# A change to a kernel

A Trainium2 kernel in raw Bass. Each change is traced through the code before it is run; then its result is given, and at the end why.

## The kernel

This version passes the check below. Parts that the changes do not touch are left out, as marked.

~~~python
from contextlib import ExitStack
import concourse.bass as bass
from concourse import mybir
F32 = mybir.dt.float32
F32R = mybir.dt.float32r
ALU = mybir.AluOpType
ACT = mybir.ActivationFunctionType
AX_X = mybir.AxisListType.X
P = 128
EPS = 1e-5
def cross_attention(nc, x, ctx, w_text, b_text, w_audio, b_audio, w_out, b_out,
                    g1, beta1, g2, beta2, g_out, beta_out, out):
    B, L, D = x.shape
    _, S, DA = ctx.shape
# ... lines 15 to 17 left out
    assert D == H == 4 * P and DA % P == 0 and S < P
# ... lines 19 to 22 left out
    BS = B * S
    KEYS = [(at, min(P, BS - at)) for at in range(0, BS, P)]
    SW = S + 3
    SC = S + 2
    NX = S + 1
    X_AT, X_ROW = 16, D + 96
    SC_AT = X_AT + D + 1
    HALF = SW + D // 2
    ROW_W = 2 * HALF
    B_AT = 512 - HALF
# ... lines 33 to 35 left out
    LIN_A, ROOT_A, SCORE_A, NX_A = A_AT, A_AT + 1, A_AT + 2, A_AT + 2 + S
    KEPT = 1.0 - 2.0 ** -12
    with ExitStack() as stack:
        f32 = lambda ap: ap.bitcast(F32)
        def sb(name, shape, dt=F32):
            return stack.enter_context(nc.sbuf_tensor(name, shape, dt))
        def sem(name):
            return stack.enter_context(nc.semaphore(name))
        psT = stack.enter_context(nc.psum_tensor("psT", [P, 512], F32))
        psY = stack.enter_context(nc.psum_tensor("psY", [P, T, 1024], F32))
        psE = stack.enter_context(nc.psum_tensor("psE", [P, 512], F32))
        psO = stack.enter_context(nc.psum_tensor("psO", [P, 512], F32))
        psD = stack.enter_context(nc.psum_tensor("psD", [P, 512], F32))
        B_BANK = (psY[:, 0, 0:512], psY[:, 1, 0:512])
        A_BANK = (psY[:, 0, 512:1024], psY[:, 1, 512:1024])
        ident = sb("ident", [P, P])
# ... lines 52 to 55 left out
        score_d = psD[:, 0:BS].rearrange("p (b s) -> p b s", b=B)
        floor = psD[:, BS:BS + 2 * T]
# ... lines 58 to 62 left out
        x_hi = sb("x_hi", [P, 2, T, D], F32R)
# ... lines 64 to 69 left out
        logits = sb("logits", [P, 2, T, S])
        neg_max = sb("neg_max", [P, B, T])
        S_A = P - S
        S_B = S - S_A
        prob = psD[:, BS + 2 * T:BS + 2 * T + T * S].rearrange("p (t s) -> p t s", t=T)
        parts = sb("parts", [P, T, 2 * S], F32R)
# ... lines 76 to 90 left out
        bo_rows = sb("bo_rows", [P, H])
        mask = sb("mask", [P, P])
        half = sb("half", [P, KD])
        gram_diag = sb("gram_diag", [P, KD])
        gram_kept = sb("gram_kept", [P, KD], F32R)
        gram_left = sb("gram_left", [P, KD])
        root = sb("root", [P, KD])
# ... lines 98 to 105 stand in the diff
        wa = sb("wa", [P, KA, H])
        cxT = sb("cxT", [P, KA, BS])
        vT = sb("vT", [P, KH, BS])
        vT_hi = sb("vT_hi", [P, KH, BS], F32R)
        vT_lo = sb("vT_lo", [P, KH, BS], F32R)
        kg_hi = sb("kg_hi", [P, KH, BS], F32R)
        kg_lo = sb("kg_lo", [P, KH, BS], F32R)
# ... lines 113 to 115 left out
        krstd = sb("krstd", [P, 4])
        room = [zs[:].rearrange("p b t h -> p (b t h)"), hid[:].rearrange("p c t h -> p (c t h)")]
        used = [0, 0]
        def borrow(where, n):
            used[where] += n
            assert used[where] <= room[where].shape[1]
            return room[where][:, used[where] - n:used[where]]
        values = borrow(0, B * H)
# ... lines 124 to 130 stand in the diff
        mean_r = kg_hi[:, 0, 0:P]
        ones = borrow(1, P)
        ones_r, diag_hi, diag_lo = kg_lo[:, 0, 0:P], kg_lo[:, 1, :], kg_lo[:, 2, :]
        kT_hi, kT_lo = vT_hi, vT_lo
        assert len(KEYS) <= KA
        vb_hi = wa[:, 0:len(KEYS), :].bitcast(F32R)
        wt = xs_rows[:, 0:2, :, X_AT:X_AT + D].rearrange("p b t d -> p (b t) d")
        wo = xs_rows[:, 2:4, :, X_AT:X_AT + D].rearrange("p b t d -> p (b t) d")
        assert KH * D == B * H
        assert KH == B
        spare_hi = x_hi[:, 1].rearrange("p t d -> p (t d)")
# ... lines 142 to 148 stand in the diff
        wo_loaded = [sem(f"wo_loaded{n}") for n in range(2)]
        ctx_loaded, vec_loaded = sem("ctx_loaded"), sem("vec_loaded")
        bt_loaded, bo_loaded = sem("bt_loaded"), sem("bo_loaded")
# ... lines 152 to 157 stand in the diff
        wc_ready, wtT_psum = sem("wc_ready"), sem("wtT_psum")
        wtT_hi_ready, wtT_lo_ready, lin_ready = sem("wtT_hi_ready"), sem("wtT_lo_ready"), sem("lin_ready")
        bc_ready, cd_cols_ready, pick_ready = sem("bc_ready"), sem("cd_cols_ready"), sem("pick_ready")
        cd_parts_ready, kT_hi_ready, kT_lo_ready = sem("cd_parts_ready"), sem("kT_hi_ready"), sem("kT_lo_ready")
        cd_hi_ready = sem("cd_hi_ready")
        cd_rows_psum, cd_rows_ready = sem("cd_rows_psum"), sem("cd_rows_ready")
        g_psum, g_hi, g_lo = sem("g_psum"), sem("g_hi"), sem("g_lo")
        mean_psum, kc_ready, ksq_ready, kvar_psum = sem("mean_psum"), sem("kc_ready"), sem("ksq_ready"), sem("kvar_psum")
        ksqsum_ready, diag_ready, krows_psum = sem("ksqsum_ready"), sem("diag_ready"), sem("krows_psum")
# ... lines 167 to 175 left out
        root_cols_ready, root_psum, root_rows_ready = sem("root_cols_ready"), sem("root_psum"), sem("root_rows_ready")
# ... lines 177 to 179 left out
        W_BANK = (psT[:], B_BANK[0], psD[:], psO[:])
        V_BANK = (A_BANK[0], A_BANK[1], B_BANK[1], psE[:])
        VAL_BANK = (psT[:], B_BANK[0], A_BANK[1])
        KSQ = (kSq0, A_BANK[1][:, 0:BS], B_BANK[1][:, 0:BS], psE[:, 0:BS])
        M_BANK = (psO[:], A_BANK[0], B_BANK[0], A_BANK[1])
        C_BANK, D_BANK = psE[:], psD[:]
        TURNED = (B_BANK[1][:, 0:P], B_BANK[1][:, P:3 * P], psE[:, 0:3 * P], psD[:])
        ROOT_BANK = psD[:]
# ... lines 188 to 197 left out
        inv_ready, probT_psum = sem("inv_ready"), sem("probT_psum")
# ... lines 199 to 205 left out
        SUM_P = {(LAST - 1, 0): psO[:], (LAST - 1, 1): A_BANK[0], (LAST, 0): A_BANK[1], (LAST, 1): B_BANK[1]}
# ... lines 207 to 211 left out
        PLACES = ((True, val_a, 0, 0, S), (True, val_a, S, 0, S_A), (True, val_b, 0, S_A, S), (False, val_b, S_B, 0, S))
        def segments(n):
            at, w = KEYS[n]
            for q in range(B):
                for high, dst, row, first, last in PLACES:
                    lo, hi = max(q * S + first, at), min(q * S + last, at + w)
                    if lo < hi:
                        yield high, dst, q, row + lo - q * S - first, lo - at, hi - lo
        SEGMENTS = [sum(1 for n in range(len(KEYS)) for seg in segments(n) if seg[2] == q) for q in range(B)]
# ... lines 221 to 240 left out
        def _(sp):
# ... lines 242 to 251 left out
            def copy_gram(k):
                sp.wait_ge(gram_ready, k + 1)
                one = f32(proj[:, 0:1, k, SW:SW + D])
                sp.dma_start(f32(proj[:, 1:B, k, SW:SW + D]), one.to_broadcast([P, B - 1, D])).then_inc(t_copied, 16)
            def body(b, i, live):
# ... lines 257 to 271 left out
                if isinstance(i, int) and (i, b) == (0, B - 1):
                    for k in range(KD):
                        copy_gram(k)
                    sp.wait_ge(val_psum, len(KEYS))
                    for n in range(len(KEYS)):
                        sp.wait_ge(val_hi_ready, n + 1)
                        sp.wait_ge(val_lo_ready, n + 1)
                        for high, dst, q, row, at, w in segments(n):
                            src = f32(vb_hi) if high else vbuf
                            sp.dma_start(f32(dst[row:row + w, q, :]), src[at:at + w, n, :]).then_inc(val_placed[q], 16)
# ... lines 282 to 312 left out
        def _(pool):
            nc.gpsimd.memset(ident[:], 1.0).then_inc(pool_own, 1)
            nc.gpsimd.memset(mean_of, 1.0 / H).then_inc(ones_ready, 1)
            nc.gpsimd.memset(ones, 1.0).then_inc(ones_ready, 1)
            nc.gpsimd.memset(neg_half[:], -0.5).then_inc(pool_own, 1)
            pool.wait_ge(pool_own, 1)
            nc.gpsimd.affine_select(out=ident[:], in_=ident[:], compare_op=ALU.is_equal, fill=0.0, base=0,
                                    pattern=[[-1, P]], channel_multiplier=1).then_inc(ident_ready, 1)
            nc.gpsimd.memset(score_c[:], 0.0).then_inc(extras_ready, 1)
            nc.gpsimd.memset(stat[:], 1.0).then_inc(extras_ready, 1)
            nc.gpsimd.memset(xs_rows[:, :, :, X_AT - 1:X_AT], 1.0).then_inc(extras_ready, 1)
# ... lines 324 to 329 stand in the diff
            pool.wait_ge(pool_own, 3 + 2 * KD)
            nc.gpsimd.affine_select(out=mask[:], in_=mask[:], compare_op=ALU.is_gt, fill=0.5, base=0,
                                    pattern=[[1, P]], channel_multiplier=-1).then_inc(pool_own, 1)
            nc.gpsimd.memset(f32(proj[:, :, :, NX_A:NX_A + 1]), -1.0 / D).then_inc(extras_ready, 1)
# ... lines 334 to 339 stand in the diff
            def out_lo(k):
                pool.wait_ge(wo_hi_ready, k + 1)
                nc.gpsimd.tensor_tensor(wo_lo[:, k, :], wo[:, k, :], f32(wo_hi[:, k, :]), ALU.subtract).then_inc(wo_ready, 1)
            for k in range(KH):
                out_lo(k)
            def triangle(k):
                pool.wait_ge(pool_own, 5 + 2 * KD)
                pool.wait_ge(g_lo, k + 1)
                nc.gpsimd.tensor_tensor(rest[k][:, 0:P], f32(rest[k][:, 0:P]), mask[:], ALU.mult).then_inc(mask_ready, 1)
                at = SW + k * P
                nc.gpsimd.tensor_tensor(upper[:, k, :], f32(proj[:, 0, k, at:at + P]), mask[:], ALU.mult).then_inc(upper_ready, 1)
# ... lines 351 to 355 left out
            nc.gpsimd.tensor_tensor(krstd[:, 0:3], kvar[:, 0:3], neg_half[:, 0:3], ALU.pow).then_inc(krstd_ready, 1)
            def every_batch(cols):
                return cols.rearrange("p (a k) -> p a k", a=1).to_broadcast([P, B, KD])
# ... lines 359 to 362 left out
            nc.gpsimd.tensor_tensor(proj[:, :, :, LIN_B], every_batch(lin[:]), f32(proj[:, :, :, LIN_A]), ALU.subtract).then_inc(lin_lo_ready, 1)
            for k in range(KD):
                pool.wait_ge(turned_ready, k + 1)
                at = SW + k * P
                nc.gpsimd.tensor_tensor(proj[:, 0, k, at:at + P], f32(proj[:, 0, k, at:at + P]), f32(upper[:, k, :]), ALU.add).then_inc(gram_ready, 1)
            pool.wait_ge(gs_loaded, 32)
            nc.gpsimd.tensor_scalar(gain[:], gain[:], float(H) ** 0.5, 0.0, ALU.mult, ALU.add).then_inc(gain_ready, 1)
            pool.wait_ge(gain_ready, 1)
            def gain_of(b, i, t, lag):
                q = (b - lag) % B
                wait_if_positive(pool, z_ready, T, i, T * (b - lag) + t + 1)
                nc.gpsimd.tensor_tensor(zs[:, q, t, :], zs[:, q, t, :], gain[:], ALU.mult).then_inc(zg_ready, 1)
            def shift_of(b, i, t, lag):
                q = (b - lag) % B
                wait_if_positive(pool, zg_ready, T, i, T * (b - lag) + t + 1)
                nc.gpsimd.tensor_tensor(zs[:, q, t, :], zs[:, q, t, :], shift[:], ALU.add).then_inc(out_ready, 1)
            def body(b, i, live):
# ... lines 380 to 382 left out
                if live(4):
                    q = (b - 4) % B
                    wait_if_positive(pool, rstd_ready, 1, i, b - 1)
                    nc.gpsimd.tensor_tensor(shift2[:, q, :], sc[:, q, :, NX], rstd[:, b, T:2 * T], ALU.mult).then_inc(shift2_ready, 1)
# ... lines 387 to 392 left out
            def inverse_root(n, q, at, w):
                pool.wait_ge(stat_ready, n)
                nc.gpsimd.tensor_tensor(rstd[:, q, at:at + w], stat_eps[:, q, at:at + w], neg_half[:, 0:w], ALU.pow).then_inc(rstd_ready, 1)
            def mean_shift(n, j):
                pool.wait_ge(rstd_ready, n)
                nc.gpsimd.tensor_tensor(shift2[:, j % B, :], sc[:, j % B, :, NX], rstd[:, j % B, T:2 * T], ALU.mult).then_inc(shift2_ready, 1)
            def late_gain(j, t):
                pool.wait_ge(z_ready, T * j + t + 1)
                nc.gpsimd.tensor_tensor(zs[:, j % B, t, :], zs[:, j % B, t, :], gain[:], ALU.mult).then_inc(zg_ready, 1)
            def late_shift(j, t):
                pool.wait_ge(zg_ready, T * j + t + 1)
                nc.gpsimd.tensor_tensor(zs[:, j % B, t, :], zs[:, j % B, t, :], shift[:], ALU.add).then_inc(out_ready, 1)
# ... lines 405 to 423 left out
        def _(act):
# ... lines 425 to 427 left out
            nc.scalar.activation(waste_act[:, 0, 0:1], mean_of[:, 0:1], ACT.Exp).then_inc(act_own, 1)
            def load_row(row, v, loaded):
                act.dma_start(row[:], v.rearrange("(a h) -> a h", a=1).to_broadcast([P, H])).then_inc(loaded, 16)
            def text_sum(n, k):
                act.wait_ge(wt_loaded[k], 16)
                act.wait_ge(act_own, n + 1)
                nc.scalar.activation(waste_act[:, 0, :], wt[:, k, :], ACT.Copy, scale=-1.0 / H,
                                     accum_out=sums[:, k:k + 1]).then_inc(act_own, 1)
            def audio(k):
                act.wait_ge(vT_psum, k + 1)
                for dst, made in ((vT, vT_ready), (vT_hi, vT_hi_ready)):
                    nc.scalar.activation(dst[:, k, :], V_BANK[k][:, 0:BS], ACT.Identity,
                                         bias=vec_cols[:, 3 * KH + k:3 * KH + k + 1]).then_inc(made, 1)
            nc.scalar.activation(mean_r, mean_of, ACT.Copy).then_inc(mean_r_ready, 1)
            act.wait_ge(ones_ready, 2)
            nc.scalar.activation(ones_r, ones, ACT.Copy).then_inc(mean_r_ready, 1)
            def out_hi(n):
                act.wait_ge(wo_loaded[n], 16)
                for k in (2 * n, 2 * n + 1):
                    nc.scalar.activation(wo_hi[:, k, :], wo[:, k, :], ACT.Copy).then_inc(wo_hi_ready, 1)
# ... lines 448 to 454 left out
            for k in range(KH):
                act.wait_ge(wtT_psum, k + 1)
                nc.scalar.activation(wtT_hi[:, k, :], W_BANK[k], ACT.Copy).then_inc(wtT_hi_ready, 1)
            for k in range(KA):
                act.wait_ge(cxT_psum, k + 1)
                nc.scalar.activation(cxT[:, k, :], V_BANK[k][:, 0:BS], ACT.Copy).then_inc(cxT_ready, 1)
            act.wait_ge(gram_sq_ready, 1)
            gram_square(KD - 1)
            def t_hi(k):
                act.wait_ge(g_psum, k + 1)
                nc.scalar.activation(proj[:, 0, k, SW + k * P:SW + D], W_BANK[k][:, 0:D - k * P], ACT.Copy, scale=2.0).then_inc(g_hi, 1)
            act.wait_ge(vec_ready, 1)
            audio(0)
# ... lines 468 to 475 stand in the diff
            load_row(bo_rows, b_out, bo_loaded)
            load_row(gain, g_out, gs_loaded)
            load_row(shift, beta_out, gs_loaded)
            t_hi(0)
            t_hi(1)
            for k in range(KH):
                act.wait_ge(kc_ready, k + 1)
                act.wait_ge(vT_hi_ready, KH)
                nc.scalar.activation(KSQ[k], kT[:, k, :], ACT.Square).then_inc(ksq_ready, 1)
            for k in range(2, KD):
                t_hi(k)
            for k, bank in enumerate((0, 0, 1, 2)):
                act.wait_ge(turned_psum, bank + 1)
                act.wait_ge(upper_ready, k + 1)
                nc.scalar.activation(proj[:, 0, k, SW:SW + (k + 1) * P], TURNED[k], ACT.Copy).then_inc(turned_ready, 1)
            def value_hi(n):
                w = KEYS[n][1]
                act.wait_ge(vmean_ready, n + 1)
                nc.scalar.activation(vb_hi[0:w, n, :], vbuf[0:w, n, :], ACT.Identity, bias=vmean[0:w, 1, n:n + 1]).then_inc(val_hi_ready, 1)
            for k in range(KH):
# ... lines 496 to 498 left out
                if k >= 1:
                    act.wait_ge(kT_ready, k)
                    nc.scalar.activation(kg_hi[:, k - 1, :], kT[:, k - 1, :], ACT.Copy, scale=g1s[:, k - 1:k]).then_inc(kg_hi_ready, 1)
            act.wait_ge(kT_ready, KH)
            nc.scalar.activation(kg_hi[:, KH - 1, :], kT[:, KH - 1, :], ACT.Copy, scale=g1s[:, KH - 1:KH]).then_inc(kg_hi_ready, 1)
            def hi_part(b, i, t):
                wait_if_positive(act, xT_psum, T, i, T * b + t + 1)
                wait_if_positive(act, proj_psum, T, i, T * (b - 2) + t + 1)
                nc.scalar.activation(x_hi[:, b % 2, t, :], psT[:], ACT.Copy).then_inc(x_hi_ready, 1)
            def score_hi(k):
                act.wait_ge(m_psum, k + 1)
                nc.scalar.activation(proj[:, :, k, SCORE_A:SCORE_A + S],
                                     M_BANK[k][:, 0:BS].rearrange("p (b s) -> p b s", b=B), ACT.Copy).then_inc(m_hi, 1)
            def keys_hi(k):
                act.wait_ge(kT_ready, k + 1)
                act.wait_ge(val_psum, len(KEYS))
                nc.scalar.activation(kT_hi[:, k, :], kT[:, k, :], ACT.Copy).then_inc(kT_hi_ready, 1)
            hi_part(0, 0, 0)
            value_hi(0)
            for k in range(KH):
                keys_hi(k)
            value_hi(1)
            score_hi(0)
            score_hi(1)
            hi_part(0, 0, 1)
# ... lines 524 to 530 stand in the diff
                wait_if_positive(act, hid_ready, T, i, T * (b - 3) + t + 1)
                wait_if_positive(act, sq_ready, T, i, T * (b - 4) + t + 1)
                nc.scalar.activation(waste_act[:, t, :], hid[:, (b - 3) % 2, t, :], ACT.Square,
                                     bias=sc[:, q, t, NX:NX + 1],
                                     accum_out=stat[:, (b + 1) % B, T + t:T + t + 1]).then_inc(sq_ready, 1)
            def normalise(b, i, t, lag=4):
                q = (b - lag) % B
                wait_if_positive(act, shift2_ready, 1, i, b - lag + 1)
# ... lines 539 to 541 left out
                nc.scalar.activation(zs[:, q, t, :], hid[:, q % 2, t, :], ACT.Identity,
                                     bias=shift2[:, q, t:t + 1], scale=rstd[:, q, T + t:T + t + 1]).then_inc(z_ready, 1)
# ... lines 544 to 551 left out
            def prob_round(b, i):
                wait_if_positive(act, prob_ready, T, i, T * (b - 2) + T)
                wait_if_positive(act, probT_psum, 1, i, b - 2)
                nc.scalar.activation(parts[:, :, S_B:S_B + S], prob, ACT.Copy).then_inc(prob_hi_ready, 1)
            def parts_out(b, i):
                wait_if_positive(act, probT_psum, 1, i, b - 1)
                wait_if_positive(act, mix_psum, T, i, T * (b - 4) + T)
                nc.scalar.activation(parts_t[:, b % 2, :, :, :].rearrange("p t h r -> p (t h r)"), psE[:], ACT.Copy).then_inc(parts_t_ready, 1)
# ... lines 560 to 577 left out
            def params(where, row, freed, count, made):
                act.wait_ge(freed, count)
                nc.scalar.activation(where, row[:], ACT.Copy).then_inc(made, 1)
            written_out(body)
            END = STEPS // B
            def sum_weight(j, t):
                act.wait_ge(prob_ready, T * j + t + 1)
                nc.scalar.activation(weight(j, t), ident[:], ACT.Copy, scale=prob_sum[:, j % B, t:t + 1]).then_inc(weight_ready, 1)
# ... lines 586 to 591 left out
            def last_round(t):
                act.wait_ge(prob_ready, T * LAST + t + 1)
                act.wait_ge(probT_psum, LAST)
                nc.scalar.activation(parts[:, t, S_B:S_B + S], prob[:, t, :], ACT.Copy).then_inc(prob_hi_ready, 1)
            def last_parts_out(t):
                act.wait_ge(probT_psum, LAST + t + 1)
                act.wait_ge(mix_psum, T * (LAST - 1))
                nc.scalar.activation(parts_t[:, LAST % 2, t, :, :].rearrange("p h r -> p (h r)"),
                                     psE[:, 2 * t * P:2 * (t + 1) * P], ACT.Copy).then_inc(parts_t_ready, 1)
# ... lines 601 to 632 left out
        def _(dve):
# ... lines 634 to 638 left out
            def centre_text(n):
# ... lines 640 to 642 left out
                link(nc.vector.tensor_scalar(sums[:, k:k + 1], sums[:, 8 + k:9 + k], -1.0 / H, None, ALU.mult))
                nc.vector.tensor_scalar(wt[:, k, :], wt[:, k, :], sums[:, k:k + 1], None, ALU.add).then_inc(wc_ready, 1)
                dve.wait_ge(act_own, n + 2)
                nc.vector.tensor_scalar(wt[:, k + 1, :], wt[:, k + 1, :], sums[:, k + 1:k + 2], None, ALU.add).then_inc(wc_ready, 1)
# ... lines 647 to 649 left out
            nc.vector.tensor_copy(vec_cols[:], psE[:, 0:len(VECS) * KH]).then_inc(vec_ready, 1)
            for k in range(KH):
                dve.wait_ge(wtT_hi_ready, k + 1)
                nc.vector.tensor_tensor(wtT_lo[:, k, :], W_BANK[k], f32(wtT_hi[:, k, :]), ALU.subtract).then_inc(wtT_lo_ready, 1)
            for k in (1, 2):
                nc.vector.tensor_tensor_reduce(out=waste_dve[:, k, 0:H], in0=wt[:, k, :], in1=wt[:, k, :], scale=1.0, scalar=0.0,
                                               op0=ALU.mult, op1=ALU.add, accum_out=gram_diag[:, k:k + 1]).then_inc(gram_dot_ready, 1)
            dve.wait_ge(gram_sq_ready, 2)
            dve.wait_ge(gram_dot_ready, 2)
            nc.vector.tensor_scalar(gram_kept[:], gram_diag[:], KEPT, None, ALU.mult).then_inc(kept_ready, 1)
            dve.wait_ge(kept_ready, 1)
            nc.vector.tensor_tensor(gram_left[:], gram_diag[:], f32(gram_kept[:]), ALU.subtract).then_inc(left_ready, 1)
# ... lines 662 to 665 left out
            link(nc.vector.tensor_scalar(sums[:, 5:6], sums[:, 4:5], -1.0 / H, None, ALU.mult))
            nc.vector.tensor_scalar(bt_rows[:], bt_rows[:], sums[:, 5:6], None, ALU.add).then_inc(bc_ready, 1)
            def t_lo(k):
                dve.wait_ge(g_hi, k + 1)
                nc.vector.scalar_tensor_tensor(rest[k], W_BANK[k][:, 0:D - k * P], 2.0, f32(proj[:, 0, k, SW + k * P:SW + D]),
                                               ALU.mult, ALU.subtract).then_inc(g_lo, 1)
            dve.wait_ge(vec_ready, 1)
            nc.vector.scalar_tensor_tensor(cd_cols[:, :, 0], vec_cols[:, 5 * KH:6 * KH], sums[:, 5:6], g1s, ALU.add, ALU.mult).then_inc(cd_cols_ready, 1)
            nc.vector.tensor_scalar(cd_cols[:, :, 1], vec_cols[:, 4 * KH:5 * KH], SCALE, None, ALU.mult).then_inc(cd_cols_ready, 1)
# ... lines 675 to 677 left out
            nc.vector.tensor_tensor(cd_parts[:, :, 2:4], cd_cols[:], f32(cd_parts[:, :, 0:2]), ALU.subtract).then_inc(cd_parts_ready, 1)
            def linear(k):
                nc.vector.tensor_tensor_reduce(out=waste_dve[:, k, 0:H], in0=wt[:, k, :], in1=bt_rows[:], scale=2.0, scalar=0.0,
                                               op0=ALU.mult, op1=ALU.add, accum_out=lin[:, k:k + 1]).then_inc(lin_ready, 1)
            def keys_lo(k):
                dve.wait_ge(vT_hi_ready, k + 1)
                nc.vector.scalar_tensor_tensor(vT_lo[:, k, :], V_BANK[k][:, 0:BS], vec_cols[:, 3 * KH + k:3 * KH + k + 1],
                                               f32(vT_hi[:, k, :]), ALU.add, ALU.subtract).then_inc(vT_lo_ready, 1)
# ... lines 686 to 696 left out
            def lo_part(b, i, t):
                wait_if_positive(dve, x_hi_ready, T, i, T * b + t + 1)
                nc.vector.tensor_tensor(x_lo[:, b % 2, t, :], psT[:], f32(x_hi[:, b % 2, t, :]),
                                        ALU.subtract).then_inc(x_lo_ready, 1)
            dve.wait_ge(mean_psum, 1)
            for k in range(KH):
                nc.vector.tensor_tensor(kT[:, k, :], vT[:, k, :], A_BANK[0][:, 0:BS], ALU.subtract).then_inc(kc_ready, 1)
            for k in range(1, KH):
# ... lines 705 to 711 stand in the diff
            dve.wait_ge(kvar_psum, 1)
            for n, (at, w) in enumerate(KEYS):
                last = nc.vector.tensor_scalar(kvar[0:w, n:n + 1], A_BANK[1][0:w, n:n + 1], EPS, None, ALU.add)
            last.then_inc(kvar_ready, 1)
# ... lines 716 to 726 stand in the diff
                nc.vector.tensor_tensor_reduce(out=vbuf[0:w, n, :], in0=VAL_BANK[n][0:w, :], in1=bo_rows[0:w, :], scale=1.0, scalar=0.0,
                                               op0=ALU.add, op1=ALU.add, accum_out=vmean[0:w, 0, n:n + 1]).then_inc(val_ready, 1)
                dve.wait_ge(val_ready, n + 1)
                nc.vector.tensor_scalar(vmean[0:w, 1, n:n + 1], vmean[0:w, 0, n:n + 1], -1.0 / H, None, ALU.mult).then_inc(vmean_ready, 1)
            def value_lo(n):
                w = KEYS[n][1]
                dve.wait_ge(val_hi_ready, n + 1)
                nc.vector.scalar_tensor_tensor(vbuf[0:w, n, :].bitcast(F32R), vbuf[0:w, n, :], vmean[0:w, 1, n:n + 1],
                                               f32(vb_hi[0:w, n, :]), ALU.add, ALU.subtract).then_inc(val_lo_ready, 1)
# ... lines 736 to 738 left out
            for k in range(KH):
                nc.vector.scalar_tensor_tensor(kT[:, k, :], kT[:, k, :], vec_cols[:, KH + k:KH + k + 1], A_BANK[0][:, 0:BS],
                                               ALU.mult, ALU.mult).then_inc(kn_ready, 1)
            for k in range(KH):
                dve.wait_ge(kg_hi_ready, k + 1)
                nc.vector.scalar_tensor_tensor(kg_lo[:, k, :], kT[:, k, :], g1s[:, k:k + 1], f32(kg_hi[:, k, :]),
                                               ALU.mult, ALU.subtract).then_inc(kg_lo_ready, 1)
            def score_lo(k):
                dve.wait_ge(m_hi, k + 1)
                nc.vector.tensor_tensor(proj[:, :, k, SCORE_B:SCORE_B + S], M_BANK[k][:, 0:BS].rearrange("p (b s) -> p b s", b=B),
                                        f32(proj[:, :, k, SCORE_A:SCORE_A + S]), ALU.subtract).then_inc(m_lo, 1)
            def keys_rest(k):
                dve.wait_ge(kT_hi_ready, k + 1)
                nc.vector.tensor_tensor(kT_lo[:, k, :], kT[:, k, :], f32(kT_hi[:, k, :]), ALU.subtract).then_inc(kT_lo_ready, 1)
# ... lines 753 to 760 stand in the diff
            for k in range(KH):
                keys_rest(k)
# ... lines 763 to 769 stand in the diff
            score_lo(3)
            dve.wait_ge(cd_psum, 1)
            nc.vector.tensor_copy(score_c[:, :, 1:1 + S], C_BANK[:, 0:BS].rearrange("p (b s) -> p b s", b=B)).then_inc(cd_ready, 1)
            nc.vector.tensor_tensor_reduce(out=waste_dve[:, 0, 0:H], in0=bt_rows[:], in1=bt_rows[:], scale=1.0, scalar=0.0,
                                           op0=ALU.mult, op1=ALU.add, accum_out=sums[:, 6:7]).then_inc(dve_own, 1)
            own[0] += 1
            link(nc.vector.memset(floor, H * EPS))
            dve.wait_ge(cd_ready, 1)
            def part_of_scores(b, i, t):
                q = (b - 1) % B
                wait_if_positive(dve, projB_psum, T, i, T * (b - 1) + t + 1)
                nc.vector.tensor_tensor(sc_part[:, t, :], psY[:, t, B_AT:B_AT + SC], score_c[:, q, :], ALU.add).then_inc(part_ready, 1)
            def scores_and_quad(b, i, t):
# ... lines 783 to 785 left out
                at = 512 + ROOT_A - HALF
                nc.vector.tensor_tensor(sc[:, q, t, :], psY[:, t, at:at + SC], sc_part[:, t, :], ALU.add).then_inc(sc_ready, 1)
                wait_if_positive(dve, sc_ready, T, i, T * (b - 1) + t + 1)
                nc.vector.tensor_tensor_reduce(out=waste_dve[:, t, 0:QUAD_W], in0=psY[:, t, QUAD_AT:QUAD_AT + QUAD_W],
                                               in1=xs_rows[:, q, t, X_AT - 1:X_AT - 1 + QUAD_W], scale=1.0, scalar=sums[:, 6:7],
                                               op0=ALU.mult, op1=ALU.add,
                                               accum_out=stat[:, (b + 1) % B, t:t + 1]).then_inc(quad_ready, 1)
            def guard(b, i, live):
# ... lines 794 to 798 left out
                nc.vector.scalar_tensor_tensor(stat_eps[:, b, :], stat[:, b, :], H * EPS, floor, ALU.add, ALU.max).then_inc(stat_ready, 1)
            def residual(b, i, t):
# ... lines 801 to 804 left out
                nc.vector.scalar_tensor_tensor(hid[:, (b - 3) % 2, t, :], psO[:], inv_sum[:, q, t:t + 1],
                                               xs[:, q, t, :], ALU.mult, ALU.add).then_inc(hid_ready, 1)
            def shifted_logits(b, i):
# ... lines 808 to 811 left out
                for t in range(T):
                    nc.vector.scalar_tensor_tensor(logits[:, b % 2, t, :], sc[:, q, t, 1:1 + S], rstd[:, b, t:t + 1],
                                                   score_d[:, q, :], ALU.mult, ALU.add).then_inc(logits_ready, 1)
# ... lines 815 to 822 left out
            def prob_rest(b, i):
                wait_if_positive(dve, prob_hi_ready, 1, i, b - 1)
                nc.vector.tensor_tensor(parts[:, :, S_B + S:2 * S], prob[:, :, 0:S_A], f32(parts[:, :, S_B:S_B + S_A]), ALU.subtract)
                nc.vector.tensor_tensor(parts[:, :, 0:S_B], prob[:, :, S_A:S], f32(parts[:, :, S_B + S_A:S_B + S]),
                                        ALU.subtract).then_inc(prob_lo_ready, 1)
# ... lines 828 to 855 left out
            def gained(j, t):
# ... lines 857 to 860 left out
                nc.vector.scalar_tensor_tensor(zs[:, q, t, :], hid[:, j % 2, t, :], sc[:, q, t, NX:NX + 1], GAIN_P,
                                               ALU.add, ALU.mult).then_inc(gained_ready, 1)
            def gained_sum(j, t):
# ... lines 864 to 867 left out
                nc.vector.scalar_tensor_tensor(zs[:, q, t, :], SUM_P[j, t], mean_sum[:, j - LAST + 1, t:t + 1], gain[:],
                                               ALU.add, ALU.mult).then_inc(gained_ready, 1)
            def scaled(j, t, roots, gains):
# ... lines 871 to 874 left out
                nc.vector.scalar_tensor_tensor(zs[:, q, t, :], zs[:, q, t, :], rstd[:, q, T + t:T + t + 1], SHIFT_P,
                                               ALU.mult, ALU.add).then_inc(out_tail, 1)
            def score_guard(at, w, quads):
                q = (LAST + 2) % B
                dve.wait_ge(quad_ready, quads)
                if at + w > T:
                    dve.wait_ge(sq_ready, T * (LAST - 1))
                nc.vector.scalar_tensor_tensor(stat_eps[:, q, at:at + w], stat[:, q, at:at + w], H * EPS, floor[:, 0:w],
                                               ALU.add, ALU.max).then_inc(stat_ready, 1)
            def sum_guard(j, t, w):
                dve.wait_ge(sq_ready, T * j + t + w)
                dve.wait_ge(sums_ready, 2 * (j - LAST + 1) + 2)
                nc.vector.tensor_tensor(stat_eps[:, j % B, T + t:T + t + w], stat[:, j % B, T + t:T + t + w],
                                        eps_sum[:, j - LAST + 1, t:t + w], ALU.add).then_inc(stat_ready, 1)
            def sums_of(j):
                q, n = j % B, j - LAST + 1
                dve.wait_ge(prob_ready, T * j + T)
                nc.vector.tensor_tensor(mean_sum[:, n, :], sc[:, q, :, NX], prob_sum[:, q, :], ALU.mult).then_inc(sums_ready, 1)
                nc.vector.scalar_tensor_tensor(eps_sum[:, n, :], prob_sum[:, q, :], H * EPS, prob_sum[:, q, :],
                                               ALU.mult, ALU.mult).then_inc(sums_ready, 1)
            def last_logits(t):
# ... lines 896 to 898 left out
                nc.vector.scalar_tensor_tensor(logits[:, LAST % 2, t, :], sc[:, q, t, 1:1 + S], rstd[:, r, t:t + 1], score_d[:, q, :],
                                               ALU.mult, ALU.add).then_inc(logits_ready, 1)
                dve.wait_ge(logits_ready, T * LAST + t + 1)
                nc.vector.reduce_max(neg_max[:, q, t:t + 1], logits[:, LAST % 2, t, :], axis=AX_X, negate=True).then_inc(max_ready, 1)
            def last_rest(t):
                dve.wait_ge(prob_hi_ready, LAST + t + 1)
                nc.vector.tensor_tensor(parts[:, t, S_B + S:2 * S], prob[:, t, 0:S_A], f32(parts[:, t, S_B:S_B + S_A]), ALU.subtract)
                nc.vector.tensor_tensor(parts[:, t, 0:S_B], prob[:, t, S_A:S], f32(parts[:, t, S_B + S_A:S_B + S]),
                                        ALU.subtract).then_inc(prob_lo_ready, 1)
# ... lines 908 to 935 left out
            scaled(LAST, 0, STEPS + 3, 4)
            sum_guard(LAST, 1, 1)
            gained_sum(LAST, 1)
            scaled(LAST, 1, STEPS + 4, 5)
        @block.tensor
        def _(pe):
            def parts3(a_hi, a_lo, b_hi, b_lo):
# ... lines 943 to 949 stand in the diff
                    last = nc.tensor.transpose(W_BANK[k][:, j * P:(j + 1) * P], wt[:, j, k * P:(k + 1) * P], ident[:])
                    if j == KD - 1:
                        last.then_inc(wtT_psum, 1)
            def audio_product(k):
                for j in range(KA):
                    last = nc.tensor.matmul(V_BANK[k][:, 0:BS], wa[:, j, k * P:(k + 1) * P], cxT[:, j, :],
                                            start=(j == 0), stop=(j == KA - 1))
                last.then_inc(vT_psum, 1)
            pe.wait_ge(ident_ready, 1)
            keep_busy(8, psE)
# ... lines 960 to 964 left out
            nc.tensor.transpose(psE[:, 0:len(VECS) * KH], vec_rows[:], ident[0:len(VECS) * KH, 0:len(VECS) * KH]).then_inc(vec_psum, 1)
            pe.wait_ge(ctx_loaded, 16)
            for k in range(KA):
                for b in range(B):
                    last = nc.tensor.transpose(V_BANK[k][:, b * S:(b + 1) * S], cx[:, b, k * P:(k + 1) * P], ident[0:S, 0:S])
                last.then_inc(cxT_psum, 1)
# ... lines 971 to 977 left out
            def less_root(k):
                pe.wait_ge(root_rows_ready, 2)
                nc.tensor.matmul(W_BANK[k][:, 0:D - k * P], root_rows[:, 0, k * P:(k + 1) * P], root_rows[:, 1, k * P:D],
# ... lines 981 to 987 left out
            for k in range(KD):
                last = nc.tensor.transpose(ROOT_BANK[0:1, k * P:(k + 1) * P], f32(root_cols[:, k:k + 1]), ident[:])
            last.then_inc(root_psum, 1)
# ... lines 991 to 1000 left out
            for n, (k, v) in enumerate(passes):
                last = nc.tensor.matmul(A_BANK[0][:, 0:BS], mean_r, v[:, k, :], start=(n == 0), stop=(n == len(passes) - 1))
            last.then_inc(mean_psum, 1)
# ... lines 1004 to 1008 left out
            def turn(j):
                pe.wait_ge(mask_ready, j + 1)
                for k in range(j + 1):
                    last = nc.tensor.transpose(TURNED[j][:, k * P:(k + 1) * P], f32(rest[k][:, (j - k) * P:(j - k + 1) * P]), ident[:])
                if j > 0:
                    last.then_inc(turned_psum, 1)
            def values_product(n):
                at, keys = KEYS[n]
                passes = [(h, a, w) for h in range(KH) for a, w in parts3(vT_hi, vT_lo, wo_hi, wo_lo)]
                for m, (h, a, w) in enumerate(passes):
                    last = nc.tensor.matmul(VAL_BANK[n][0:keys, :], a[:, h, at:at + keys], w[:, h, :],
                                            start=(m == 0), stop=(m == len(passes) - 1))
                last.then_inc(val_psum, 1)
            def key_scales():
                pe.wait_ge(mean_r_ready, 2)
# ... lines 1024 to 1037 stand in the diff
            pe.wait_ge(g_lo, 2)
            values_product(1)
            key_scales()
            pe.wait_ge(kvar_ready, 1)
            values_product(2)
            def transpose_x(b, i, t):
                pe.wait_ge(x_loaded[b][t], 16 * (i + 1))
                wait_if_positive(pe, x_lo_ready, T, i, T * b + t)
                for k in range(KD):
                    last = nc.tensor.transpose(psT[:, k * P:(k + 1) * P], xs[:, b, t, k * P:(k + 1) * P], ident[:])
                last.then_inc(xT_psum, 1)
            def score_weights(k):
                passes = [(h, a, w) for h in range(KH) for a, w in parts3(wtT_hi, wtT_lo, kg_hi, kg_lo)]
                for n, (h, a, w) in enumerate(passes):
                    if k == 0 and n % 3 == 0:
                        pe.wait_ge(kg_lo_ready, h + 1)
                    last = nc.tensor.matmul(M_BANK[k][:, 0:BS], a[:, h, k * P:(k + 1) * P], w[:, h, :],
                                            start=(n == 0), stop=(n == len(passes) - 1))
                last.then_inc(m_psum, 1)
            def constant_rows():
                pe.wait_ge(turned_ready, KD)
                pe.wait_ge(cd_parts_ready, 2)
                for m, (part, made) in enumerate(((kT_hi, kT_hi_ready), (kT_lo, kT_lo_ready))):
                    pe.wait_ge(made, KH)
                    for h in range(KH):
                        last = nc.tensor.matmul(C_BANK[0:4, 0:BS], cd_parts[:, h, :], part[:, h, :],
                                                start=(m == h == 0), stop=(m == 1 and h == KH - 1))
                last.then_inc(cd_rows_psum, 1)
            def constant(n, bank):
                for m in range(2):
                    last = nc.tensor.matmul(bank[:, 0:BS], pick[:, n, :], cd_rows[:, m, :], start=(m == 0), stop=(m == 1))
                last.then_inc(cd_psum, 1)
# ... lines 1070 to 1075 left out
            pe.wait_ge(val_ready, len(KEYS))
# ... lines 1077 to 1079 left out
            pe.wait_ge(pick_ready, 2)
            pe.wait_ge(cd_rows_ready, 1)
            constant(0, C_BANK)
            pe.wait_ge(lin_lo_ready, 2)
            pe.wait_ge(gram_ready, KD)
            def transpose_prob(b, i):
                wait_if_positive(pe, prob_lo_ready, 1, i, b - 1)
# ... lines 1087 to 1093 stand in the diff
                if isinstance(i, int) and (i, b, t) == (0, 2, 0):
                    pe.wait_ge(t_copied, 16 * KD)
                wait_if_positive(pe, x_hi_ready, T, i, T * (b - 1) + t + 1)
                wait_if_positive(pe, quad_ready, T, i, T * (b - 2) + t + 1)
                first = isinstance(i, int) and (i, b, t) == (0, 1, 0)
                if first:
                    pe.wait_ge(m_lo, 3)
                for n in range(2 * KD):
# ... lines 1102 to 1104 left out
                    if n == at:
                        within()
                    to = B_AT + right * HALF
                    nc.tensor.matmul(psY[:, t, to:to + HALF], x_hi[:, par, t, k * P:(k + 1) * P],
                                     proj[:, q, k, right * HALF:(right + 1) * HALF], start=(k == 0), stop=False)
                wait_if_positive(pe, x_lo_ready, T, i, T * (b - 1) + t + 1)
                for k in range(2):
                    last = nc.tensor.matmul(psY[:, t, B_AT + SW + k * P:512], x_lo[:, par, t, k * P:(k + 1) * P],
                                            proj[:, q, k, SW + k * P:HALF], start=False, stop=(k == 1))
                last.then_inc(projB_psum, 1)
                if between is not None:
                    between(b, i)
                for k in range(KD):
                    skip = P if k == KD - 1 else 0
                    last = nc.tensor.matmul(psY[:, t, 512 + skip:512 + HALF], x_lo[:, par, t, k * P:(k + 1) * P],
                                            proj[:, q, k, HALF + skip:ROW_W], start=False, stop=(k == KD - 1))
                last.then_inc(proj_psum, 1)
            def mix(b, i, t, lag):
# ... lines 1123 to 1127 left out
                for n, (v, rows) in enumerate(((val_a, P), (val_b, S + S_B))):
                    last = nc.tensor.matmul(psO[:], parts_t[0:rows, (b - lag) % 2, t, n, :], v[0:rows, q, :],
                                            start=(n == 0), stop=(n == 1))
                last.then_inc(mix_psum, 1)
            def body(b, i, live):
# ... lines 1133 to 1138 left out
                if live(1):
                    project(b, i, 0, within=lambda: fill(0), at=2)
                if live(3):
                    mix(b, i, 1, 3)
                if live(1):
                    project(b, i, 1, transpose_prob if live(2) else None, within=lambda: fill(1), at=3)
# ... lines 1145 to 1155 left out
            def mix_on(j, t):
                pe.wait_ge(parts_t_ready, j + 1 if j < LAST else LAST + t + 1)
                for n, (v, rows) in enumerate(((val_a, P), (val_b, S + S_B))):
                    last = nc.tensor.matmul(SUM_P[j, t], parts_t[0:rows, j % 2, t, n, :], v[0:rows, j % B, :],
                                            start=False, stop=(n == 1))
                last.then_inc(mix_psum, 1)
            def last_transposes(t):
# ... lines 1163 to 1169 stand in the diff
            project(0, END, 1, transpose_prob)
            weighted(LAST - 1, 0)
            mix_on(LAST - 1, 0)
            weighted(LAST - 1, 1)
            last_transposes(0)
            mix_on(LAST - 1, 1)
            weighted(LAST, 0)
# ... lines 1177 to 1199 left out
~~~

## The check

Each version is built for the chip and then run in the instruction-level simulator with its race detector on. The run must end, and the outputs must be finite and agree with the reference within bounds. A version can fail by a data race, a semaphore race, a deadlock, NaN or inf, wrong values, a read of memory that it has not written, or a refusal by the build. The simulator fills memory that was never written with NaN and refuses most reads of bytes that still belong to an earlier tile.

## Change 1, to the kernel above

~~~diff
--- before.py
+++ after.py
@@ -98,8 +98,8 @@
         root_cols = sb("root_cols", [P, KD], F32R)
         cd_cols = sb("cd_cols", [P, KH, 2])
         cd_parts = sb("cd_parts", [P, KH, 4], F32R)
-        cd_rows = sb("cd_rows", [4, 2, BS], F32R)
-        pick = sb("pick", [4, 2, P], F32R)
+        cd_rows = sb("cd_rows", [P, 2, BS], F32R)
+        pick = sb("pick", [P, 2, P], F32R)
         sums = sb("sums", [P, 16])
         vmean = sb("vmean", [P, 2, len(KEYS)])
         lin = sb("lin", [P, KD])
@@ -124,7 +124,8 @@
         vbuf = values[:, 0:len(KEYS) * H].rearrange("p (n h) -> p n h", n=len(KEYS))
         cx = values[:, 0:B * DA].rearrange("p (b d) -> p b d", b=B)[0:S]
         kSq0 = borrow(0, BS)
-        kSqSum = borrow(0, BS)
+        kSqSum = borrow(0, len(KEYS) * P)
+        kSqLive, kSqPad = kSqSum[:, 0:BS], kSqSum[:, BS:len(KEYS) * P]
         g_cross = borrow(0, P)
         kT = borrow(1, KH * BS).rearrange("p (k n) -> p k n", k=KH)
         mean_of = borrow(1, P)
@@ -142,7 +143,7 @@
         spare_lo = x_lo[:, 1].rearrange("p t d -> p (t d)")
         rest = [spare_lo[:, 0:D], spare_lo[:, D:2 * D - P], spare_hi[:, 0:2 * P], spare_hi[:, 2 * P:3 * P]]
         upper = spare_hi[:, 3 * P:7 * P].rearrange("p (k n) -> p k n", k=KD)
-        root_rows = x_hi[0:1, 0]
+        root_rows = x_hi[:, 0]
         val_a, val_b = wo_hi, wo_lo
         wt_loaded = [sem(f"wt_loaded{k}") for k in range(KD)]
         wa_loaded = sem("wa_loaded")
@@ -152,6 +153,7 @@
         gs_loaded, t_copied = sem("gs_loaded"), sem("t_copied")
         mean_r_ready = sem("mean_r_ready")
         ident_ready, ones_ready, gain_ready = sem("ident_ready"), sem("ones_ready"), sem("gain_ready")
+        zeros_ready = sem("zeros_ready")
         cxT_psum, cxT_ready = sem("cxT_psum"), sem("cxT_ready")
         vec_psum, vec_ready = sem("vec_psum"), sem("vec_ready")
         vT_psum, vT_ready, vT_hi_ready, vT_lo_ready = sem("vT_psum"), sem("vT_ready"), sem("vT_hi_ready"), sem("vT_lo_ready")
@@ -324,6 +326,7 @@
             nc.gpsimd.memset(xs_rows[:, :, :, X_AT + D:X_AT + D + 1], 1.0).then_inc(extras_ready, 1)
             nc.gpsimd.memset(half[:], 0.5).then_inc(extras_ready, 1)
             nc.gpsimd.memset(mask[:], 1.0).then_inc(pool_own, 1)
+            nc.gpsimd.memset(kSqPad, 0.0).then_inc(zeros_ready, 1)
             for k in range(KD):
                 for at in (0, A_AT):
                     nc.gpsimd.memset(f32(proj[:, :, k, at:at + SW]), 0.0).then_inc(pool_own, 1)
@@ -334,6 +337,9 @@
             pool.wait_ge(pool_own, 4 + 2 * KD)
             nc.gpsimd.affine_select(out=mask[:], in_=mask[:], compare_op=ALU.is_ge, fill=0.0, base=0,
                                     pattern=[[1, P]], channel_multiplier=-1).then_inc(pool_own, 1)
+            nc.gpsimd.memset(f32(root_rows), 0.0).then_inc(zeros_ready, 1)
+            nc.gpsimd.memset(f32(pick[:]), 0.0).then_inc(zeros_ready, 1)
+            nc.gpsimd.memset(f32(cd_rows[:]), 0.0).then_inc(zeros_ready, 1)
             pool.wait_ge(left_ready, 2)
             pool.wait_ge(extras_ready, 6)
             nc.gpsimd.tensor_tensor(root[:], gram_left[:], half[:], ALU.pow).then_inc(root_ready, 1)
@@ -468,8 +474,9 @@
             out_hi(0)
             audio(1)
             act.wait_ge(root_psum, 1)
-            nc.scalar.activation(root_rows[:, 1, :], ROOT_BANK[0:1, :], ACT.Copy, scale=-1.0).then_inc(root_rows_ready, 1)
-            nc.scalar.activation(root_rows[:, 0, :], ROOT_BANK[0:1, :], ACT.Copy).then_inc(root_rows_ready, 1)
+            act.wait_ge(zeros_ready, 4)
+            nc.scalar.activation(root_rows[0:1, 1, :], ROOT_BANK[0:1, :], ACT.Copy, scale=-1.0).then_inc(root_rows_ready, 1)
+            nc.scalar.activation(root_rows[0:1, 0, :], ROOT_BANK[0:1, :], ACT.Copy).then_inc(root_rows_ready, 1)
             out_hi(1)
             audio(2)
             audio(3)
@@ -524,7 +531,7 @@
             value_hi(2)
             score_hi(2)
             act.wait_ge(cd_rows_psum, 1)
-            nc.scalar.activation(cd_rows[:, 0, :], C_BANK[0:4, 0:BS], ACT.Copy).then_inc(cd_hi_ready, 1)
+            nc.scalar.activation(cd_rows[0:4, 0, :], C_BANK[0:4, 0:BS], ACT.Copy).then_inc(cd_hi_ready, 1)
             score_hi(3)
             def square(b, i, t):
                 q = (b - 3) % B
@@ -705,7 +712,7 @@
                 dve.wait_ge(ksq_ready, k + 1)
                 if k > 1:
                     dve.wait_ge(ksqsum_ready, k - 1)
-                nc.vector.tensor_tensor(kSqSum, kSq0 if k == 1 else kSqSum, KSQ[k], ALU.add).then_inc(ksqsum_ready, 1)
+                nc.vector.tensor_tensor(kSqLive, kSq0 if k == 1 else kSqLive, KSQ[k], ALU.add).then_inc(ksqsum_ready, 1)
             link(nc.vector.memset(kvar[:], 1.0))
             for k in range(2, KD):
                 t_lo(k)
@@ -716,11 +723,11 @@
             linear(KD - 1)
             dve.wait_ge(krstd_ready, 1)
             for n, (at, w) in enumerate(KEYS):
-                nc.vector.tensor_scalar(diag_hi[0:w, at:at + w], ident[0:w, 0:w], krstd[0:w, n:n + 1], None, ALU.mult).then_inc(diag_ready, 1)
+                nc.vector.tensor_scalar(diag_hi[:, at:at + w], ident[:, 0:w], krstd[:, n:n + 1], None, ALU.mult).then_inc(diag_ready, 1)
             for n, (at, w) in enumerate(KEYS):
                 dve.wait_ge(diag_ready, n + 1)
-                nc.vector.scalar_tensor_tensor(diag_lo[0:w, at:at + w], ident[0:w, 0:w], krstd[0:w, n:n + 1],
-                                               f32(diag_hi[0:w, at:at + w]), ALU.mult, ALU.subtract).then_inc(diag_ready, 1)
+                nc.vector.scalar_tensor_tensor(diag_lo[:, at:at + w], ident[:, 0:w], krstd[:, n:n + 1],
+                                               f32(diag_hi[:, at:at + w]), ALU.mult, ALU.subtract).then_inc(diag_ready, 1)
             def value(n):
                 w = KEYS[n][1]
                 dve.wait_ge(val_psum, n + 1)
@@ -753,8 +760,9 @@
             lo_part(0, 0, 0)
             value(1)
             value(2)
+            dve.wait_ge(zeros_ready, 4)
             for n in range(2):
-                nc.vector.tensor_tensor(pick[:, n, :], ident[0:4, n:n + 1].to_broadcast([4, P]),
+                nc.vector.tensor_tensor(pick[0:4, n, :], ident[0:4, n:n + 1].to_broadcast([4, P]),
                                         ident[0:4, n + 2:n + 3].to_broadcast([4, P]), ALU.add).then_inc(pick_ready, 1)
             value_lo(0)
             score_lo(0)
@@ -763,7 +771,7 @@
             score_lo(1)
             value_lo(1)
             dve.wait_ge(cd_hi_ready, 1)
-            nc.vector.tensor_tensor(cd_rows[:, 1, :], C_BANK[0:4, 0:BS], f32(cd_rows[:, 0, :]), ALU.subtract).then_inc(cd_rows_ready, 1)
+            nc.vector.tensor_tensor(cd_rows[0:4, 1, :], C_BANK[0:4, 0:BS], f32(cd_rows[0:4, 0, :]), ALU.subtract).then_inc(cd_rows_ready, 1)
             lo_part(0, 0, 1)
             score_lo(2)
             value_lo(2)
@@ -943,7 +951,7 @@
                 return (a_hi, b_hi), (a_hi, b_lo), (a_lo, b_hi)
             def keep_busy(count, bank):
                 for n in range(count):
-                    nc.tensor.matmul(bank[:, 0:P], ident[:], ident[:], start=True, stop=True)
+                    nc.tensor.matmul(bank[:, 3 * P:4 * P], ident[:], ident[:], start=True, stop=True)
             def text_transposes(j):
                 pe.wait_ge(wc_ready, j + 1)
                 for k in range(KH):
@@ -1024,14 +1032,15 @@
                 pe.wait_ge(diag_ready, 2 * len(KEYS))
                 for at, w in KEYS:
                     for n, d in enumerate((diag_hi, diag_lo)):
-                        last = nc.tensor.matmul(A_BANK[0][:, at:at + w], ones_r[0:w, :], d[0:w, at:at + w], start=(n == 0), stop=(n == 1))
+                        last = nc.tensor.matmul(A_BANK[0][:, at:at + w], ones_r, d[:, at:at + w], start=(n == 0), stop=(n == 1))
                 last.then_inc(krows_psum, 1)
             pe.wait_ge(wo_ready, KH)
             pe.wait_ge(g_lo, 1)
             values_product(0)
             pe.wait_ge(ksqsum_ready, KH - 1)
+            pe.wait_ge(zeros_ready, 1)
             for n, (at, w) in enumerate(KEYS):
-                last = nc.tensor.matmul(A_BANK[1][0:w, n:n + 1], kSqSum[:, at:at + w], mean_of[:, 0:1], start=True, stop=True)
+                last = nc.tensor.matmul(A_BANK[1][:, n:n + 1], kSqSum[:, at:at + P], mean_of[:, 0:1], start=True, stop=True)
             last.then_inc(kvar_psum, 1)
             for j in range(KD):
                 turn(j)
@@ -1087,7 +1096,7 @@
                 wait_if_positive(pe, parts_t_ready, 1, i, b - 2)
                 for t in range(T):
                     nc.tensor.transpose(psE[:, 2 * t * P:(2 * t + 1) * P], f32(parts[:, t, S_B:2 * S]), ident[:])
-                    last = nc.tensor.transpose(psE[:, (2 * t + 1) * P:(2 * t + 2) * P], f32(parts[:, t, 0:P]), ident[:])
+                    last = nc.tensor.transpose(psE[0:S + S_B, (2 * t + 1) * P:(2 * t + 2) * P], f32(parts[:, t, 0:S + S_B]), ident[:])
                 last.then_inc(probT_psum, 1)
             def project(b, i, t, between=None, within=None, at=None):
                 q, par = (b - 1) % B, (b - 1) % 2
@@ -1163,7 +1172,7 @@
                 pe.wait_ge(prob_lo_ready, LAST + t + 1)
                 pe.wait_ge(parts_t_ready, LAST + t)
                 nc.tensor.transpose(psE[:, 2 * t * P:(2 * t + 1) * P], f32(parts[:, t, S_B:2 * S]), ident[:])
-                nc.tensor.transpose(psE[:, (2 * t + 1) * P:(2 * t + 2) * P], f32(parts[:, t, 0:P]), ident[:]).then_inc(probT_psum, 1)
+                nc.tensor.transpose(psE[0:S + S_B, (2 * t + 1) * P:(2 * t + 2) * P], f32(parts[:, t, 0:S + S_B]), ident[:]).then_inc(probT_psum, 1)
             mix(0, END, 0, 3)
             project(0, END, 0)
             mix(0, END, 1, 3)
~~~

### Trace

1. Hunks in order.
   - `cd_rows` and `pick` grow from 4 to P partitions.
   - `kSqSum` becomes `len(KEYS) * P` wide, split into `kSqLive` and `kSqPad`.
   - `root_rows` becomes all partitions of `x_hi[:, 0]`.
   - Semaphore `zeros_ready` is new.
   - Pool gains four memsets, each incrementing `zeros_ready`.
   - ACT waits for `zeros_ready` 4 and writes `root_rows[0:1]`; later it writes `cd_rows[0:4, 0]`.
   - DVE sums into `kSqLive`, builds `diag_hi` and `diag_lo` on all rows, waits for `zeros_ready` 4, and writes `pick[0:4]` and `cd_rows[0:4, 1]`.
   - PE: `keep_busy` moves to columns 3P:4P; the row-scale matmul contracts over 128 rows; the variance matmul waits for `zeros_ready` 1 and outputs 128 rows; the second probability transpose shrinks to S + S_B rows, in the loop and in the tail.

2. Sizes. S comes from `ctx.shape`, and its value is not printed. `vmean` and `KEYS` use chunks 0, 1 and 2, and `VAL_BANK` has three entries, so 256 < BS <= 384 with B = KH = 4, giving S from 65 to 96. S = 77 serves as a sample: BS = 308, KEYS = (0,128), (128,128), (256,52), S_A = 51, S_B = 26, S + S_B = 103. `val_b` rows already run to S + S_B, so that sum must be at most 128.

3. Space. Does widening `cd_rows` and `pick` cost SBUF? A tensor with few partitions already reserves its bytes on all 128, so nothing grows. `borrow(0, 384)` replaces `borrow(0, 308)`, adding 76 elements. The printed total is 2048 + 308 + 384 + 128 = 2868 elements, and `zs` holds B*T*H = 2048*T. T indexes two row tiles in the code (`SUM_P` has t of 0 and 1), so 4096 are available. `g_cross` only moves up, with its own range.

4. `kSqPad`: who writes it before PE reads it? Chunk n = 2 reads `kSqSum[:, 256:384]`, live for 256:308 and pad for 308:384. Pool's `memset(kSqPad, 0.0)` is the first increment of `zeros_ready`, and PE has `pe.wait_ge(zeros_ready, 1)` before the loop. Could a later memset supply the 1 first? All four increments come from Pool. Each Q7 core takes instructions in order and completion needs all eight cores, so a later memset cannot complete before the first. The live part is covered by `ksqsum_ready` at KH - 1.

5. Does anything race with the pad memset? It is borrowed space disjoint from `values`, `kSq0` and `g_cross`. Later writers of `zs` follow the `kvar_psum` chain: PE increments it after the last matmul, DVE waits on it, and `kvar_ready`, `krstd_ready`, `kn_ready` and so on follow. This is the same chain that frees the live columns.

6. Variance output. `A_BANK[1][:, n:n+1]` is now 128 rows. The bank held `KSQ[1]`, whose DVE read is finished at `ksqsum_ready` KH - 1. Rows past 52 of column 2 are 0, and DVE reads only `[0:w]`. `values_product(2)` reuses the bank after `kvar_ready`, so the read precedes the rewrite.

7. Diagonals. DVE now reads `krstd[:, 2:3]` on rows 52 to 127. Are they written and finite? `link(nc.vector.memset(kvar[:], 1.0))` fills kvar, the chunk loop overwrites rows 0:w, and Pool raises `kvar[:, 0:3]` to -0.5 over every row, giving 1 in the padding. `ident[52:128, 0:52]` is 0, so `diag_hi` there is 0 * 1 = 0, and `diag_lo` is 0 - 0. Each `diag_lo` waits for `diag_ready` n + 1, the matching `diag_hi`.

8. Row-scale matmul: `ones_r` is written whole by an ACT copy from `ones` [P, P], and PE waits for `mean_r_ready` 2 and `diag_ready` 6. Operands are [128,128] and [128,w] into `A_BANK[0][:, at:at+w]`. Extra rows add 1 * 0. Values are unchanged.

9. `root_rows`. Pool zeros `f32(root_rows)`, 128 rows by T*D. ACT waits `root_psum` 1 and `zeros_ready` 4, then overwrites row 0. Can the zero land after row 0? The root_rows memset is the second increment, so 4 covers it. PE waits `root_rows_ready` 2 and thereby also follows the memset. `less_root` now contracts over 128 rows, 127 of them 0 in both operands: the product is unchanged.

10. Does `x_hi[:, 0]` have another user at that time? `hi_part(0, 0, 0)` is issued by ACT after every `t_hi(k)`, each of which waits `g_psum`, PE's finished less_root groups. `rest` and `upper` use index 1 of `x_lo` and `x_hi`. Aliases in left-out lines cannot be excluded; none is printed.

11. Deadlock question: the three later memsets follow `pool.wait_ge(pool_own, 4 + 2 * KD)`, met by Pool's own instructions: ident, neg_half, mask, 2*KD projection fills and the first mask select make exactly 4 + 2*KD. `kSqPad` increments `zeros_ready`, not `pool_own`, so those counts stand. The ACT wait also stands behind `root_psum`, which needs Pool's later `root`. No new wait faces a cycle.

12. `pick` and `cd_rows`. DVE waits `zeros_ready` 4 before writing `pick[0:4]`, and later writes `cd_rows[0:4, 1]` on the same queue. ACT's `cd_rows[0:4, 0]` comes after its own wait in step 9. PE's `constant` waits `pick_ready` 2 and `cd_rows_ready` 1, both DVE increments after the zero wait. Rows 4 to 127 are 0 * 0. The DVE subtract takes one PSUM input and one SBUF input, both starting at partition 0.

13. The shrunken transposes: `parts[:, t, 0:103]` is [128,103], the output `psE[0:103, P:2P]` is [103,128], and the identity is 128 square. ACT's `parts_out` still reads `psE[:]`. Are rows 103:128 ever written? Columns 0:3P are written on all rows by `TURNED[2]`, and 0:BS again by `constant`. Columns 3P:4P would be unwritten without `keep_busy(8, psE)`, which now writes `bank[:, 3 * P:4 * P]` on all partitions. That write is the identity product, 0 and 1, hence finite. The old version covered those rows by its 128-row transpose.

14. Does stale content reach a result? `mix` and `mix_on` use `parts_t[0:rows]` with rows = S + S_B for n = 1, exactly the freshly transposed rows. For n = 0, S_B:2S is 128 wide, all rows fresh. The stale rows are copied but never multiplied.

15. Bits and order on psE: transposes do not accumulate, and C_BANK groups begin with start. `last_transposes(t)` still waits `parts_t_ready` LAST + t, so PE does not write the bank during ACT's read.

16. `keep_busy` on other banks: the first psE call precedes the vec transpose in columns 0:len(VECS)*KH and precedes `V_BANK[3]`, columns 0:BS. Further calls in left-out lines, if any, would now hit columns 384:512. Those lines are not shown, and the printed code gives no conflict.

17. Weighing. The edits pad contractions to 128 rows with zeros and trim a transpose to the rows used. No fault was found. The riskiest new access is ACT's read of `psE[:]` in rows 103:128 of columns 3P:4P; the moved `bank[:, 3 * P:4 * P]` in `keep_busy`, called on psE, closes it. Remaining doubt lies in unseen aliases of `x_hi[:, 0]` and unseen `keep_busy` calls. The forecast is that the version will pass.

Verdict before the run: it passes the check (chance of passing: 88 in 100).

### Result

The version passed the check. It also gave the right result on a Trainium2 chip.

## Why change 1 passed

A near version read memory that it had not written, or went out of bounds:

~~~text
RuntimeError: Attempt to read data for psum tensor psE (id: 3) accessed memory that's partially uninitialized
~~~

From that version to this one:

~~~diff
--- before.py
+++ after.py
@@ -952,5 +952,5 @@
             def keep_busy(count, bank):
                 for n in range(count):
-                    nc.tensor.matmul(bank[:, 0:P], ident[:], ident[:], start=True, stop=True)
+                    nc.tensor.matmul(bank[:, 3 * P:4 * P], ident[:], ident[:], start=True, stop=True)
             def text_transposes(j):
                 pe.wait_ge(wc_ready, j + 1)
~~~

The riskiest place is `psE` when ACT runs `parts_out` and reads `psE[:]`. The changed `transpose_prob` writes only `psE[0:S + S_B, ...]` in its second transpose for each t. For t = 1 that is columns 3P:4P, so rows S + S_B to 127 there are no longer written by it. Before the change, `parts[:, t, 0:P]` filled all 128 rows.

Among the printed writers, `TURNED[2]` fills columns 0:3P on every row, and the products of width BS reach at most 3P. What fills 3P:4P is `keep_busy(8, psE)`, now aimed at `bank[:, 3 * P:4 * P]`: identity times identity on all partitions, before any read.

The near version differs only in that line, with `bank[:, 0:P]`, and its message says the read of `psE` was "partially uninitialized". The message does not name the reader; `psE[:]` in `parts_out` is the likely one.

The rule comes from the check and the message: every PSUM byte read must have been written, even if its value is later unused. The unused rows do no harm, since `mix` takes `parts_t[0:rows]` with rows S + S_B for `val_b`.

On the chip this version gave the right result; the near version there is not run.

The trace in hindsight. The forecast was right. Step 13 decided it: it asked whether rows past S + S_B of columns 3P:4P are ever written and closed that with the moved `keep_busy` output; step 14 showed that their values are never used. 

The sample S = 77 is a guess, since the value of S is not printed, but the finding needs only S + S_B < P, which the near version's message bears out. Step 10 rests partly on left-out lines: the increment of `g_psum` is not printed. Step 15's "transposes do not accumulate" is stated by the Trainium skill's PSUM page only for 1- and 2-byte elements, and these are 4-byte. For the check, the pass settles the doubts about unseen aliases of `x_hi[:, 0]` and unseen `keep_busy` calls.

To carry over. When a PSUM write is trimmed to fewer partitions while a later instruction still reads the whole bank, list for each column range which earlier write covers the dropped rows, warm-up matmuls included.
